# Moving the first pair's second residual sum from the Pool engine to the Vector engine, with the Vector step's tail reordered around it

A Trainium2 kernel in raw Bass, reviewed for correctness before it was run.

## The reference

~~~python
import numpy as np
import jax
import jax.numpy as jnp
def _softmax(x, axis=-1):
    return jax.nn.softmax(x, axis=axis)
def _gelu(x):
    return jax.nn.gelu(x, approximate=True)
def _silu(x):
    return jax.nn.silu(x)
def _sigmoid(x):
    return jax.nn.sigmoid(x)
def _layernorm(x, axis=-1, eps=1e-05):
    m = jnp.mean(x, axis=axis, keepdims=True)
    v = jnp.var(x, axis=axis, keepdims=True)
    return (x - m) / jnp.sqrt(v + eps)
def _scatter_add(tgt, idx, src, axis=0):
    return tgt.at[idx].add(src)
def _segment_sum(src, seg, n):
    return jax.ops.segment_sum(src, seg, n)
kernel_name = 'mk_seq_postln_d1_jaxref_r2_eff1e5'
def setup_inputs(seed: int=0):
    np.random.seed(seed)
    _w = jnp.asarray
    def _L0_attn_setup():
        import jax, jax.numpy as jnp
        import numpy as np
        import math
        NUM_RFS = 512
        DIM = 512
        OUT_DIM = 512
        B, S = (4, 1024)
        def _rfs(xw, ab, AB, gs):
            dot_products = jnp.einsum('...d,rd->...r', xw, ab[:, None] * gs)
            correction = (0.5 * jnp.sum(xw * xw, axis=-1))[..., None] * (ab * ab)
            return 1.0 / math.sqrt(NUM_RFS) * AB * jnp.exp(dot_products - correction)
        key = jax.random.key(seed)
        k1, k2, k3, k4 = jax.random.split(key, 4)
        x = jax.random.normal(k1, (B, S, DIM), dtype=jnp.float32) * 0.03
        input_weights = jax.random.normal(k2, (OUT_DIM, DIM), dtype=jnp.float32) * 0.03
        xis = jax.random.uniform(k3, (NUM_RFS,), dtype=jnp.float32) * 0.5
        proj_matrix = jax.random.normal(k4, (NUM_RFS, DIM), dtype=jnp.float32)
        return {'x': x, 'input_weights': input_weights, 'xis': xis, 'proj_matrix': proj_matrix}
    _L0_attn_in = _L0_attn_setup()
    def _L0_ffn_setup():
        import jax, jax.numpy as jnp
        import numpy as np
        INPUT_SIZE = 512
        OUTPUT_SIZE = 512
        key = jax.random.key(seed)
        kx, kt, kp, ktn, kpn = jax.random.split(key, 5)
        x = jax.random.normal(kx, (8, 1024, INPUT_SIZE), dtype=jnp.float32)
        theta = jax.random.normal(kt, (INPUT_SIZE, OUTPUT_SIZE), dtype=jnp.float32) * 0.02
        phi = jax.random.normal(kp, (INPUT_SIZE, OUTPUT_SIZE), dtype=jnp.float32) * 0.02
        theta_noise = jax.random.normal(ktn, (INPUT_SIZE, OUTPUT_SIZE), dtype=jnp.float32) * 0.01
        phi_noise = jax.random.normal(kpn, (INPUT_SIZE, OUTPUT_SIZE), dtype=jnp.float32) * 0.01
        return {'x': x, 'theta': theta, 'phi': phi, 'theta_noise': theta_noise, 'phi_noise': phi_noise}
    _L0_ffn_in = _L0_ffn_setup()
    _d = {'L0_attn_x': _L0_attn_in['x'], 'L0_attn_input_weights': _L0_attn_in['input_weights'], 'L0_attn_xis': _L0_attn_in['xis'], 'L0_attn_proj_matrix': _L0_attn_in['proj_matrix'], 'L0_ffn_theta': _L0_ffn_in['theta'], 'L0_ffn_phi': _L0_ffn_in['phi'], 'L0_ffn_theta_noise': _L0_ffn_in['theta_noise'], 'L0_ffn_phi_noise': _L0_ffn_in['phi_noise']}
    _x0 = _d['L0_attn_x']
    _d['L0_attn_x'] = jax.random.normal(jax.random.fold_in(jax.random.key(seed), 1), (4, 2048, 512), dtype=_x0.dtype)
    del _x0
    return _d
def reference(L0_attn_x, L0_attn_input_weights, L0_attn_xis, L0_attn_proj_matrix, L0_ffn_theta, L0_ffn_phi, L0_ffn_theta_noise, L0_ffn_phi_noise):
    def _L0_attn_ref(x, input_weights, xis, proj_matrix):
        import jax, jax.numpy as jnp
        import numpy as np
        import math
        NUM_RFS = 512
        DIM = 512
        OUT_DIM = 512
        B, S = (4, 1024)
        def _rfs(xw, ab, AB, gs):
            dot_products = jnp.einsum('...d,rd->...r', xw, ab[:, None] * gs)
            correction = (0.5 * jnp.sum(xw * xw, axis=-1))[..., None] * (ab * ab)
            return 1.0 / math.sqrt(NUM_RFS) * AB * jnp.exp(dot_products - correction)
        ab = xis
        AB = jnp.exp(xis)
        weights = _rfs(input_weights, ab, AB, proj_matrix)
        feats = _rfs(x, ab, AB, proj_matrix)
        return jnp.einsum('bsr,or->bso', feats, weights)
    def _L0_ffn_ref(x, theta, phi, theta_noise, phi_noise):
        import jax, jax.numpy as jnp
        import numpy as np
        INPUT_SIZE = 512
        OUTPUT_SIZE = 512
        real = jnp.einsum('bti,io->bto', x, jnp.cos(theta + theta_noise))
        imag = jnp.einsum('bti,io->bto', x, jnp.sin(phi + phi_noise))
        return jnp.sqrt(real * real + imag * imag)
    x = L0_attn_x
    x = _layernorm(x + _L0_attn_ref(x, L0_attn_input_weights, L0_attn_xis, L0_attn_proj_matrix), axis=-1)
    x = _layernorm(x + _L0_ffn_ref(x, L0_ffn_theta, L0_ffn_phi, L0_ffn_theta_noise, L0_ffn_phi_noise), axis=-1)
    return x
_drawn_inputs = setup_inputs
def setup_inputs(seed=0):
    import zlib
    import numpy as np
    out = dict(_drawn_inputs(seed))
    spreads = {}
    factors = {'L0_ffn_theta': 8.0, 'L0_ffn_theta_noise': 8.0}
    for name, (base, spread) in spreads.items():
        noise = np.random.default_rng([zlib.crc32(name.encode()), seed]).standard_normal(out[name].shape)
        drawn = base * np.exp(spread * noise) if base else spread * noise
        out[name] = jnp.asarray(drawn.astype(out[name].dtype))
    for name, factor in factors.items():
        out[name] = (out[name] * factor).astype(out[name].dtype)
    return out
~~~

## The kernel before

This version passed the check below.

Parts that the change does not touch are left out, as marked.

~~~python
from contextlib import ExitStack
import numpy as np
import concourse.bass as bass
from concourse import mybir
P = 128
ALU = mybir.AluOpType
ACT = mybir.ActivationFunctionType
F32 = mybir.dt.float32
F32R = mybir.dt.float32r
EPS = 1e-5
TWO_PI_A = 6.28125
TWO_PI_B = float(np.float32(2 * np.pi - TWO_PI_A))
ROUNDER = 1.5 * 2.0**23
PI_INSIDE = float(np.nextafter(np.float32(np.pi), np.float32(0)))
HALF_PI = float(np.float32(np.pi / 2))
def build(nc, xT, x, wT, xis, gsT, theta, phi, theta_noise, phi_noise, out):
    T, D = x.shape
    R = gsT.shape[1]
    O = wT.shape[1]
    B = 512
    NB = T // B
    C = D // P
    H = C // 2
    Q = H * P
# ... lines 25 to 29 left out
    turned_dram = [nc.dram_tensor(f"turned_pair_{p}", (2 * D, P), F32, kind="Internal").ap() for p in range(2)]
    norms_dram = [nc.dram_tensor(f"token_norms_{k}", (B,), F32, kind="Internal").ap() for k in range(2)]
    with ExitStack() as ctx:
        sb = lambda name, shape, dt=F32: ctx.enter_context(nc.sbuf_tensor(name, shape, dt))
        def sb_two_views(name, shape):
            with nc.sbuf_tensor(f"plain_{name}", shape, F32) as plain:
                pass
            return sb(name, shape, F32R), plain
        bank = lambda name: ctx.enter_context(nc.psum_tensor(name, [P, 512], F32))
        sem = lambda name: ctx.enter_context(nc.semaphore(name))
# ... lines 40 to 92 left out
        AB = sb("AB", [P, C])
# ... lines 94 to 164 left out
        WARM_UP = 9
        TURN_CREDIT = 2
        SQUARE_CREDIT = 2 * C
        STORE_CREDIT = 16
        PHASE_ORDER = [(j, part) for js in (range(H), range(H, C)) for part in range(2) for j in js]
        PHASE_ORDER_FIRST = [(j, part) for part in range(2) for j in range(C)]
        PLAIN = 2
        PAIRED_ORDER = [(0, "M1"), (0, "M7"), (0, "M2"), (0, "M6"), (0, "M4"), (0, "M5"), (1, "M1"),
                        (0, "M3"), (1, "M7"), (1, "M6"), (1, "M2"), (1, "M5"), (1, "M4"), (1, "M3")]
        SPLIT_ORDER = [(0, "M1"), (0, "M7"), (0, "M2"), (0, "M6"), (0, "M4"), (0, "M5"), (0, "M3")]
        ALONE_ORDER = ["M1", "M7", "M6", "M2", "M5", "M4", "M3"]
        QUARTERS = len(ALONE_ORDER)
        JOIN_ORDER = ["V", "C11", "C22", "C21"]
        JOINS = len(JOIN_ORDER)
        HALF_SUMS = ["S1", "S2", "S3", "S4"]
        QUARTER_SUMS = ["T1", "T4", "T3", "T2"]
        SUMS_ORDER = ["T1", "T3", "T2", "T4"]
# ... lines 182 to 190 left out
        NORMS_ON_PE = 2
        norm_ps = [turn_ps[1], token_ps[0]]
        FIRST_EXPONENTS = [(0, 0), (0, 1), (0, 2), (1, 0), (0, 3), (1, 1), (1, 2), (1, 3)]
        first_phase_ps = [token_ps, turn_ps + project_ps]
        wide_project_ps = project_ps + turn_ps
        BANKS = [{"sum": four[0], "M7": four[1], "M2": four[2], "M4": four[3]} for four in (token_ps, wide_project_ps)]
# ... lines 197 to 278 left out
            fetch_norms(4, 0)
            for slot in range(2):
                step(PLAIN + slot, slot, True, moved=True, behind_plain=(slot == 0))
            with sp.Fori(2, NB // 2 - 1) as pair:
                for slot in range(2):
                    step(pair * 2 + slot, slot, True, moved=True)
            step(NB - 2, 0, False, moved=True)
            last = NB - 1
            store_squares(last, 0, last_squares)
            fetch_halves(last, 0, last_raw)
            store_squares(last, 1, last_squares)
            fetch_halves(last, 1, last_raw)
            store_out(last - 1, 0)
            store_out(last - 1, 1)
            store_out(last - 1, 2)
            store_out(last - 1, 3)
            for n, i in enumerate((1, 0)):
                sp.wait_ge(out_made, C * (NB - 1) + n + 1)
                sp.dma_start(out_tiles[NB - 1][i], o_tile[:, i, :]).then_inc(out_stored[i], 16)
            sp.wait_ge(last_out_made, 1)
            sp.dma_start(out_tiles[NB - 1][2], z[:, 0, :]).then_inc(last_stored, 16)
            sp.wait_ge(last_stored, 32)
            for k in range(2):
                sp.wait_ge(out_stored[k], STORE_CREDIT + 16 * (NB * C // 2 - 1))
        @block.gpsimd
        def _(pool):
            pool.memset(norm_col[:, :, :], 0.0).then_inc(columns_cleared, 1)
            pool.memset(neg_half[:, :], -0.5).then_inc(exponent_set, 1)
            pool.memset(eps[:, :], EPS).then_inc(exponent_set, 1)
            pool.memset(minus_one[:, :], -1.0).then_inc(exponent_set, 1)
            pool.memset(root_d[:, :], float(D)**0.5).then_inc(exponent_set, 1)
            pool.memset(ident[:, :], 0.0).then_inc(ident_made, 1)
            pool.wait_ge(ident_made, 1)
            pool.affine_select(out=ident[:, :], in_=ident[:, :], compare_op=ALU.not_equal, fill=1.0,
                               base=0, pattern=[[-1, P]], channel_multiplier=1).then_inc(ident_made, 1)
            for c in range(C):
                pool.wait_ge(wT_hi_made if c else wT_first_hi_made, max(c, 1))
                pool.tensor_tensor(turned(zT_lo, c), z[:, c, :], turned(zT_hi, c).bitcast(F32), ALU.subtract).then_inc(wT_lo_made, 1)
            def add_noise(buf, c, noise, loaded, n):
                pool.wait_ge(loaded[c], 16)
                pool.dma_start(buf[:, c, :], by_chunk(noise)[:, c, :], accum_op=ALU.add).then_inc(noise_added[n + c], 16)
            steps = 0
            def count_turns(angles, whole_turns, c, n, offset):
                nonlocal steps
                angle, turns = angles[:, c, :], whole_turns[:, c, :]
                pool.wait_ge(noise_added[n + c], 16)
                if offset:
                    pool.tensor_scalar(angle, angle, offset, 1.0, ALU.add, ALU.mult).then_inc(trig_step, 1)
                    steps += 1
                    pool.wait_ge(trig_step, steps)
                pool.tensor_scalar(turns, angle, 1.0 / (2 * np.pi), ROUNDER, ALU.mult, ALU.add).then_inc(trig_step, 1)
                steps += 1
                pool.wait_ge(trig_step, steps)
                if n:
                    pool.tensor_scalar(turns, turns, -ROUNDER, -TWO_PI_A, ALU.add, ALU.mult).then_inc(turns_made, 1)
                    return
                pool.tensor_scalar(turns, turns, -ROUNDER, -TWO_PI_A, ALU.add, ALU.mult).then_inc(trig_step, 1)
                steps += 1
                pool.wait_ge(trig_step, steps)
                pool.tensor_tensor(angle, angle, turns, ALU.add).then_inc(turns_made, 1)
            for c in range(C):
                add_noise(theta_angle, c, theta_noise, theta_loaded, 0)
            for c in range(C - 1):
                count_turns(theta_angle, theta_turns, c, 0, HALF_PI)
            for c in range(C):
                add_noise(phi_angle, c, phi_noise, phi_loaded, C)
            def root2(b, j):
                n = C * b + j + 1
                pool.wait_ge(mv2_made, n)
                pool.wait_ge(damp_made, 2 * (b + 1))
                pool.tensor_tensor(var_eps2[:, j:j + 1], mv2[:, j, 1:2], damp[:, j:j + 1], ALU.add).then_inc(var2_made, 1)
                pool.wait_ge(var2_made, n)
                pool.tensor_tensor(rstd2[:, j:j + 1], var_eps2[:, j:j + 1], neg_half[:, 0:1], ALU.pow).then_inc(rstd2_made, 1)
            def make_damp(b, var_made):
                pool.wait_ge(var_made, C * (b - 1) if var_made is mv_made else C * (b + 1))
                pool.tensor_tensor(damp[:, :], mv[:, :, 1], eps[:, :], ALU.add).then_inc(damp_made, 1)
                pool.wait_ge(damp_made, 2 * b + 1)
                pool.tensor_tensor(damp[:, :], damp[:, :], eps[:, :], ALU.mult).then_inc(damp_made, 1)
            def sum_chunks(k, raw):
                pool.wait_ge(sine_made, 4 * C)
                pool.tensor_tensor(chunk_sums[k], raw[:, 0:H, :], raw[:, H:C, :], ALU.add).then_inc(chunk_sums_made, 1)
                pool.wait_ge(chunk_sums_made, 2 * k + 1)
                pool.tensor_tensor(chunk_sums[k][:, 0, :], chunk_sums[k][:, 0, :], chunk_sums[k][:, 1, :],
                                   ALU.add).then_inc(chunk_sums_made, 1)
            def pair_sum(b, p):
                pool.wait_ge(square_done, 2 * C * b + C * p + C + SQUARE_CREDIT)
                pool.tensor_tensor(parts[:, p, :, 0, :], parts[:, p, :, 0, :], parts[:, p, :, 1, :], ALU.add).then_inc(sum_made, 2)
            def pair_residual2(b, p):
                pool.wait_ge(mag_made, C * b + 2 * p + 2)
                pool.tensor_tensor(parts[:, p, :, 0, :], z[:, 2 * p:2 * p + 2, :], parts[:, p, :, 0, :], ALU.add).then_inc(y2_made, 2)
            def pair_scale2(b, p):
                n = C * b + 2 * p + 2
                both = slice(2 * p, 2 * p + 2)
                pool.wait_ge(mv2_made, n)
                pool.wait_ge(damp_made, 2 * b + 2)
                pool.tensor_tensor(var_eps2[:, both], mv2[:, both, 1], damp[:, both], ALU.add).then_inc(var2_made, 2)
                pool.tensor_tensor(neg_mean2[:, both], mv2[:, both, 0], minus_one[:, :], ALU.mult).then_inc(neg_mean2_made, 2)
                pool.wait_ge(var2_made, n)
                pool.tensor_tensor(rstd2[:, both], var_eps2[:, both], neg_half[:, :], ALU.pow).then_inc(rstd2_made, 2)
                pool.wait_ge(rstd2_made, n)
                pool.wait_ge(neg_mean2_made, n - C)
                pool.tensor_tensor(shift2[:, both], neg_mean2[:, both], rstd2[:, both], ALU.mult).then_inc(shift2_made, 2)
            pool.wait_ge(exponent_set, 4)
            count_turns(theta_angle, theta_turns, 3, 0, HALF_PI)
            pool.wait_ge(squares_made, 2 * C)
            pool.wait_ge(xT_lo_made, C)
            for c in range(C):
                count_turns(phi_angle, phi_turns, c, C, 0.0)
            make_damp(0, first_var_made)
            sum_chunks(0, theta_turns)
            sum_chunks(1, phi_turns)
            for j in range(C):
                root2(0, j)
            make_damp(1, first_var_made)
            def step(b, behind_plain=False):
                if not behind_plain:
                    pair_sum(b - 1, 1)
                pair_scale2(b - 1, 0)
                pair_scale2(b - 1, 1)
                make_damp(b, mv_made)
                pair_residual2(b, 0)
            step(PLAIN, behind_plain=True)
            with pool.Fori(PLAIN + 1, NB - 1) as b:
                step(b)
            b = NB - 1
            pair_scale2(b - 1, 0)
            pair_scale2(b - 1, 1)
            make_damp(b, mv_made)
            def residual_tile(n, j):
                pool.wait_ge(mag_made, C * b + n + 1)
                pool.tensor_tensor(parts[:, j // 2, j % 2, 0, :], last_z[:, j, :], parts[:, j // 2, j % 2, 0, :],
                                   ALU.add).then_inc(last_residual_made, 1)
            def scale_tile(n, j, mean_scale):
                one = slice(j, j + 1)
                pool.wait_ge(damp_made, 2 * b + 2)
                pool.tensor_tensor(var_eps2[:, one], mv2[:, j, 1:2], damp[:, one], ALU.add).then_inc(var2_made, 1)
                pool.tensor_tensor(neg_mean2[:, one], mv2[:, j, 0:1], mean_scale, ALU.mult).then_inc(neg_mean2_made, 1)
                pool.wait_ge(var2_made, C * b + n + 1)
                pool.tensor_tensor(rstd2[:, one], var_eps2[:, one], neg_half[:, 0:1], ALU.pow).then_inc(rstd2_made, 1)
                pool.wait_ge(rstd2_made, C * b + n + 1)
                pool.wait_ge(neg_mean2_made, C * (b - 1) + n + 1)
                pool.tensor_tensor(shift2[:, one], neg_mean2[:, one], rstd2[:, one], ALU.mult).then_inc(shift2_made, 1)
            residual_tile(0, 1)
            residual_tile(1, 0)
            for n, j in enumerate((1, 0, 3)):
                pool.wait_ge(mv2_made, C * b + n + 1)
                scale_tile(n, j, minus_one[:, 0:1])
        @block.scalar
        def _(act):
            act.sem_inc(square_done, SQUARE_CREDIT)
            for c in range(C):
                act.dma_start(z[:, c, :], by_chunk(wT)[:, c, :]).then_inc(wT_loaded[c], 16)
            def sum_square(q, j, slot, k):
                n = C * (q - NORMS_ON_PE) + j
                if not (isinstance(q, int) and n == 0):
                    act.wait_ge(sumsq_done, n)
                nc.scalar.activation(unused[:, :], x_tok[:, slot, j, :], ACT.Square,
                                     accum_out=norm_col[:, k, j:j + 1]).then_inc(sumsq_done, 1)
            def square_columns(q, c, src):
                nc.scalar.activation(squares[q][c], src[:, c, :], ACT.Square).then_inc(squares_made, 1)
            def copy_norms(q):
                act.wait_ge(norm_done, q + 1)
                nc.scalar.activation(norm_bc[:, q % 2, :], norm_ps[q][:, :], ACT.Copy).then_inc(norm_copied, 1)
            def round_total(n, made, count):
                act.wait_ge(made, count)
                nc.scalar.activation(total_hi[n], totals[n][:, 0, :], ACT.Copy).then_inc(total_hi_made, 1)
            def split_hi(b, raw):
                if b:
                    act.wait_ge(xT_loaded, 16 * b)
                for c in range(C):
                    if b == 0:
                        act.wait_ge(xT_first_loaded[c], 16)
                    if b == 0 and c == H:
                        round_total(0, squares_summed, 3)
                    nc.scalar.activation(xT_hi[:, c, :], raw[:, c, :], ACT.Copy).then_inc(xT_hi_made, 1)
            for c in range(C):
                act.wait_ge(gs_loaded[c], 16)
                nc.scalar.activation(gs_hi[:, c, :], gs_raw[:, c, :], ACT.Copy).then_inc(gs_hi_made, 1)
                act.wait_ge(wT_loaded[c], 16)
                if c:
                    nc.scalar.activation(turned(zT_hi, c), z[:, c, :], ACT.Copy).then_inc(wT_hi_made, 1)
                square_columns(0, c, z)
            act.wait_ge(xis_loaded, 16)
            nc.scalar.activation(AB[:, :], ab[:, :], ACT.Exp).then_inc(AB_made, 1)
            split_hi(0, xT_first)
            for c in range(C):
                square_columns(1, c, xT_first)
            copy_norms(0)
            def weights(j, n):
                k = n % 2
                act.wait_ge(expo_made, n + 1)
                nc.scalar.activation(W_raw[:, k, :], expo[:, k, :], ACT.Exp, scale=ab[:, j:j + 1]).then_inc(exp_done, 2)
                act.wait_ge(exp_done, 2 * (n + 1))
                act.wait_ge(W_scale_made, 1)
                nc.scalar.activation(W_hi[:, j, :], W_raw[:, k, :], ACT.Copy,
                                     scale=W_scale[:, j:j + 1]).then_inc(W_hi_made, 1)
            def features(n, j, k=None):
                exponents = F_raw[:, j, :] if k is None else expo[:, k, :]
                act.wait_ge(expo_made, n + 1)
                nc.scalar.activation(F_hi[:, j, :], exponents, ACT.Exp, scale=ab[:, j:j + 1]).then_inc(exp_done, 1)
                nc.scalar.activation(F_raw[:, j, :], exponents, ACT.Exp, scale=ab[:, j:j + 1]).then_inc(exp_done, 1)
            for n, (q, j) in enumerate(FIRST_EXPONENTS):
                if q == 0:
                    weights(j, n)
                else:
                    if j == 0:
                        copy_norms(1)
                    features(n, j, n % 2)
            act.wait_ge(project_done, 2 * C)
            act.wait_ge(columns_cleared, 1)
            act.wait_ge(x_loaded[1], 16)
            for j in range(C):
                sum_square(2, j, 1, 0)
            split_hi(1, xT_second)
            def sine(angles, raw, c, hi, n):
                act.wait_ge(angle_made, n + c + 1)
                nc.scalar.activation(hi, angles[:, c, :], ACT.Sin).then_inc(sine_made, 1)
                nc.scalar.activation(raw[:, c, :], angles[:, c, :], ACT.Sin).then_inc(sine_made, 1)
            def cosine(c):
                sine(theta_angle, theta_turns, c, cos_hi[:, c, :], 0)
            def round_columns(h):
                both = slice(H * h, H * h + H)
                nc.scalar.activation(xT_hi[:, both, :], xT_raw[:, both, :], ACT.Copy).then_inc(xT_hi_made, H)
            def token_mean(b, j, scale):
                n = C * b + j
                act.wait_ge(y_made, n + 1)
                if n:
                    act.wait_ge(neg_mean1_made, n)
                nc.scalar.activation(o_tile[:, 0, :], z[:, j, :], ACT.Copy, scale=scale,
                                     accum_out=neg_mean1[:, j:j + 1]).then_inc(neg_mean1_made, 1)
            def first_step():
                def round_turned(j):
                    act.wait_ge(turn_done, j + 1)
                    nc.scalar.activation(turned(zT_hi, j), turn_ps[j % 2][:, :], ACT.Copy).then_inc(zT_hi_made, 1)
                def square(j, part):
                    act.wait_ge(phase_done, PHASE_ORDER_FIRST.index((j, part)) + 1)
                    nc.scalar.activation((re2_first, im2_first)[part][:, j, :], first_phase_ps[part][j][:, :],
                                         ACT.Square).then_inc(square_done, 1)
                def magnitude(j):
                    act.wait_ge(sum_made, j + 1)
                    nc.scalar.activation(mag_first[:, j, :], re2_first[:, j, :], ACT.Sqrt).then_inc(mag_made, 1)
# ... lines 520 to 779 left out
        def _(pe):
# ... lines 781 to 933 left out
            RIGHT = {"M1": quarter(cos_hi, cos_lo, 0), "M2": quarter(cos_hi, cos_lo, H), "M3": quarter(low_sin_hi, low_sin_lo, 0),
                     "M4": quarter_sum("T4"), "M5": quarter_sum("T1"), "M6": quarter_sum("T2"), "M7": quarter_sum("T3")}
            LEFT = {"M1": 0, "M2": 1, "M4": 2, "M5": 3, "M6": 4, "M7": 5, "M3": 6}
            OPENS = ["M1", "M7", "M2", "M4"]
# ... lines 938 to 1012 left out
        def _(dve):
# ... lines 1014 to 1138 left out
            def next_exponent(b, slot, j, banks=project_ps + project_ps):
                if j >= 2:
                    dve.wait_ge(exp_done, 2 * (C * (b + 2) + j - 1))
                exponent(C * (b + 2) + j, j, slot, banks[j], expo[:, j % 2, :])
            def pair_stats2(b, p, i):
                dve.wait_ge(y2_made, C * b + 2 * p + 2)
                nc.vector.bn_stats(stats2[:, 2 * p + i, :], parts[:, p, i, 0, :]).then_inc(stats2_made, 1)
# ... lines 1146 to 1210 left out
            def second_step():
# ... lines 1212 to 1281 left out
                first_norm2(2)
                first_norm2(3)
                split_sums("T2")
                pair_residual2(b, 0)
                split_sums("T4")
                pair_sum(b, 1)
                split_columns(b + 2, 0)
            def pair_sum(b, p):
                dve.wait_ge(square_done, 2 * C * b + C * p + C + SQUARE_CREDIT)
                tt(parts[:, p, :, 0, :], parts[:, p, :, 0, :], parts[:, p, :, 1, :], ALU.add).then_inc(sum_made, 2)
            def pair_residual2(b, p):
                dve.wait_ge(mag_made, C * b + 2 * p + 2)
                tt(parts[:, p, :, 0, :], z[:, 2 * p:2 * p + 2, :], parts[:, p, :, 0, :], ALU.add).then_inc(y2_made, 2)
            def turn_squares(b, p, src=z, squares=turned_squares):
                both = slice(2 * p, 2 * p + 2)
                dve.wait_ge(y_made, C * b + 2 * p + 2)
                nc.vector.transpose(squares[p], src[:, both, :]).then_inc(squares_turned, 1)
            def landed_half_sums(b, p, raws=pair_raw):
                n = 8 * (b - PLAIN) + 4 * p
                raw = raws[p]
                A11, A12, A21, A22 = [raw[:, k * Q:(k + 1) * Q] for k in (0, 1, 6, 2)]
                S1, S2, S3, S4 = [raw[:, (3 + k) * Q:(4 + k) * Q] for k in range(4)]
                dve.wait_ge(halves_landed[p], 48 * (b - PLAIN + 1))
                tt(S1, A22, A21, ALU.add).then_inc(half_sums_made, 1)
                tt(S3, A11, A21, ALU.subtract).then_inc(half_sums_made, 1)
                dve.wait_ge(half_sums_made, n + 1)
                tt(S2, S1, A11, ALU.subtract).then_inc(half_sums_made, 1)
                dve.wait_ge(half_sums_made, n + 3)
                tt(S4, A12, S2, ALU.subtract).then_inc(half_sums_made, 1)
            def split_halves(b, p, his=pair_hi, los=pair_lo, raws=pair_raw):
                dve.wait_ge(halves_hi_made, 2 * (b - PLAIN) + p + 1)
                dve.wait_ge(half_sums_made, 8 * (b - PLAIN) + 4 * p + 4)
                lower(los[p][:, 0:3 * Q], raws[p][:, 0:3 * Q], his[p][:, 0:3 * Q]).then_inc(halves_lo_made, 1)
            def split_half_sums(b, p, his=pair_hi, los=pair_lo, raws=pair_raw):
                dve.wait_ge(half_sums_hi_made, 2 * (b - PLAIN) + p + 1)
                lower(los[p][:, 3 * Q:7 * Q], raws[p][:, 3 * Q:7 * Q], his[p][:, 3 * Q:7 * Q]).then_inc(half_sums_lo_made, 1)
            def join_V(b, p, bank, place, **how):
                dve.wait_ge(U_copied, 2 * (b - PLAIN) + p + 1)
                dve.wait_ge(quarter_done, quarters_done(b, p, "M7", **how))
                tt(place[:, 1, 0, :], BANKS[bank]["M7"][:, :], place[:, 1, 0, :], ALU.add).then_inc(joined, 1)
            def join_C11(b, p, bank, place, **how):
                dve.wait_ge(first_copied, 2 * (b - PLAIN) + p + 1)
                dve.wait_ge(quarter_done, quarters_done(b, p, "M2", **how))
                tt(place[:, 0, 0, :], BANKS[bank]["M2"][:, :], place[:, 0, 0, :], ALU.add).then_inc(joined, 1)
            def join_C22(b, p, bank, place):
                dve.wait_ge(W_copied, 2 * (b - PLAIN) + p + 1)
                tt(place[:, 1, 1, :], BANKS[bank]["M7"][:, :], place[:, 1, 1, :], ALU.add).then_inc(joined, 1)
            def join_C21(b, p, bank, place, **how):
                dve.wait_ge(joined, joins_done(b, p, "V"))
                dve.wait_ge(quarter_done, quarters_done(b, p, "M4", **how))
                tt(place[:, 1, 0, :], BANKS[bank]["M4"][:, :], place[:, 1, 0, :], ALU.add).then_inc(joined, 1)
            def open_step(b, pair, slot, behind_plain=False):
                dve.wait_ge(x_loaded[slot], 16 * (pair + 1))
                if behind_plain:
                    dve.wait_ge(y2_made, C * (b - 1) + 2)
                    residual1(b, slot, 0)
                    pair_stats2(b - 1, 0, 0)
                    residual1(b, slot, 1)
                    turn_squares(b, 0)
                    split_columns(b + 1, 1)
                    pair_stats2(b - 1, 0, 1)
                    pair_stats2_made(b - 1, 0)
                    stats1(b, 0)
                    pair_moments2(0)
                    stats1_made(b, 0)
                    dve.wait_ge(damp_made, 2 * b - 1)
                    moments1(0)
                else:
                    pair_stats2(b - 1, 0, 1)
                    pair_stats2_made(b - 1, 0)
                    residual1(b, slot, 0)
                    pair_moments2(0)
                    stats1(b, 0)
                    stats1_made(b, 0)
                    residual1(b, slot, 1)
                    moments1(0)
                    turn_squares(b, 0)
                pair_residual2(b - 1, 1)
                pair_stats2(b - 1, 1, 0)
                residual1(b, slot, 2)
                pair_stats2(b - 1, 1, 1)
                pair_stats2_made(b - 1, 1)
                stats1(b, 1)
                pair_moments2(1)
                stats1_made(b, 1)
                residual1(b, slot, 3)
                moments1(1)
                turn_squares(b, 1)
                stats1(b, 2)
                stats1_made(b, 2)
                stats1(b, 3)
                moments1(2)
                stats1_made(b, 3)
                dve.wait_ge(norms_loaded, 16 * (b + 2 - NORMS_ON_PE + 1))
                next_exponent(b, slot, 0, wide_project_ps)
                moments1(3)
                next_exponent(b, slot, 1, wide_project_ps)
                landed_half_sums(b, 0)
                split_halves(b, 0)
                next_exponent(b, slot, 2, wide_project_ps)
                split_half_sums(b, 0)
                next_exponent(b, slot, 3, wide_project_ps)
            def step(b, pair, slot, behind_plain=False):
                first, second = parts[:, 0], parts[:, 1]
                open_step(b, pair, slot, behind_plain)
                landed_half_sums(b, 1)
                split_halves(b, 1)
                split_feature_pair(C * (b + 2) + 1, 0)
                split_feature_pair(C * (b + 2) + 3, 1)
                split_half_sums(b, 1)
                join_V(b, 0, 0, first)
                join_C11(b, 0, 0, first)
                join_C22(b, 0, 0, first)
                join_C21(b, 0, 0, first)
                join_V(b, 1, 1, second)
                pair_sum(b, 0)
                join_C11(b, 1, 1, second)
                turn_norms(b + 3, 1 - slot)
                join_C22(b, 1, 1, second)
                join_C21(b, 1, 1, second)
                split_columns(b + 2, 0)
                split_columns(b + 2, 1)
                pair_stats2(b, 0, 0)
            def last_steps():
                e, b = NB - 2, NB - 1
                first, second = parts[:, 0], parts[:, 1]
                open_step(e, NB // 2 - 1, 0)
                def sum_tile(p, i, squares):
                    dve.wait_ge(square_done, 2 * C * b + SQUARE_CREDIT + squares)
                    tile = halves_of(p, True)[:, i]
                    tt(tile[:, 0, :], tile[:, 0, :], tile[:, 1, :], ALU.add).then_inc(sum_made, 1)
                def residual_tile(p, i, n):
                    dve.wait_ge(mag_made, C * b + n + 3)
                    tile = halves_of(p, True)[:, i, 0, :]
                    tt(tile, last_z[:, 2 * p + i, :], tile, ALU.add).then_inc(y2_made, 1)
                def stats_tile(j, made, n):
                    dve.wait_ge(made, n)
                    nc.vector.bn_stats(stats2[:, j, :], halves_of(j // 2, True)[:, j % 2, 0, :]).then_inc(stats2_made, 1)
                def moments_tile(n, j):
                    dve.wait_ge(stats2_made, C * b + n + 1)
                    moments(j, stats2, mv2, mv2_made)
                split_feature_pair(C * (e + 2) + 1, 0)
                split_feature_pair(C * (e + 2) + 3, 1)
                landed_half_sums(e, 1)
                split_halves(e, 1)
                split_half_sums(e, 1)
                join_V(e, 0, 0, first, split=True)
                join_C11(e, 0, 0, first, split=True)
                join_C22(e, 0, 0, first)
                join_C21(e, 0, 0, first, split=True)
                dve.wait_ge(x_loaded[1], 16 * (NB // 2))
                residual1(b, 1, 0, last_z, wide_project_ps)
                stats1(b, 0, last_z)
                pair_sum(e, 0)
                residual1(b, 1, 1, last_z, wide_project_ps)
                turn_squares(b, 0, last_z, last_squares)
                stats1(b, 1, last_z)
                residual1(b, 1, 2, last_z, wide_project_ps)
                pair_stats2(e, 0, 0)
                pair_stats2(e, 0, 1)
                pair_stats2_made(e, 0)
                residual1(b, 1, 3, last_z, wide_project_ps)
                pair_moments2(0)
                turn_squares(b, 1, last_z, last_squares)
                stats1(b, 2, last_z)
                stats1(b, 3, last_z)
                for j in range(C):
                    stats1_made(b, j)
                    moments1(j)
                join_V(e, 1, 0, second, alone=True)
                join_C11(e, 1, 0, second, alone=True)
                landed_half_sums(b, 0, last_raw)
                split_halves(b, 0, last_hi, last_lo, last_raw)
                join_C22(e, 1, 0, second)
                split_half_sums(b, 0, last_hi, last_lo, last_raw)
                join_C21(e, 1, 0, second, alone=True)
                landed_half_sums(b, 1, last_raw)
                pair_sum(e, 1)
                split_halves(b, 1, last_hi, last_lo, last_raw)
                join_V(b, 0, 1, first, alone=True)
                split_half_sums(b, 1, last_hi, last_lo, last_raw)
                join_C11(b, 0, 1, first, alone=True)
                pair_residual2(e, 1)
                join_C22(b, 0, 1, first)
                join_C21(b, 0, 1, first, alone=True)
                pair_stats2(e, 1, 0)
                pair_stats2(e, 1, 1)
                pair_stats2_made(e, 1)
                sum_tile(0, 1, 4)
                pair_moments2(1)
                sum_tile(0, 0, 4)
                join_V(b, 1, 0, last_parts, alone=True)
                join_C11(b, 1, 0, last_parts, alone=True)
                stats_tile(1, last_residual_made, 1)
                moments_tile(0, 1)
                join_C22(b, 1, 0, last_parts)
                join_C21(b, 1, 0, last_parts, alone=True)
                stats_tile(0, last_residual_made, 2)
                moments_tile(1, 0)
                sum_tile(1, 1, 7)
                sum_tile(1, 0, 8)
                residual_tile(1, 1, 0)
                residual_tile(1, 0, 1)
                stats_tile(3, y2_made, C * b + 1)
                moments_tile(2, 3)
                stats_tile(2, y2_made, C * b + 2)
                moments_tile(3, 2)
                dve.wait_ge(last_deviation_made, 1)
                nc.vector.reciprocal(rstd2[:, 2:3], rstd2[:, 2:3]).then_inc(last_root_made, 1)
                normalise(1, 2, z[:, 0, :], last_parts[:, 0, 0, :], last_root_made, mv2, rstd2, last_out_made)
            first_step()
            second_step()
            for slot in range(2):
                step(PLAIN + slot, 1, slot, behind_plain=(slot == 0))
            with dve.Fori(2, NB // 2 - 1) as pair:
                for slot in range(2):
                    step(pair * 2 + slot, pair, slot)
            last_steps()
def kernel(**inputs):
    import concourse.bacc as _bacc
    from concourse.bass_utils import run_bass_kernel_spmd as _run
    x = np.asarray(inputs["L0_attn_x"])
    tokens = x.reshape(-1, x.shape[-1])
    w = np.asarray(inputs["L0_attn_input_weights"])
    gs = np.asarray(inputs["L0_attn_proj_matrix"])
    laid = {
        "xT": tokens.T, "x": tokens, "wT": w.T, "xis": inputs["L0_attn_xis"], "gsT": gs.T,
        "theta": inputs["L0_ffn_theta"], "phi": inputs["L0_ffn_phi"],
        "theta_noise": inputs["L0_ffn_theta_noise"], "phi_noise": inputs["L0_ffn_phi_noise"],
    }
    nc = _bacc.Bacc("TRN2", target_bir_lowering=False, num_devices=1)
    arrays, args = {}, []
    for name, a in laid.items():
        a = np.ascontiguousarray(a)
        arrays[f"in_{name}"] = a
        args.append(nc.dram_tensor(f"in_{name}", a.shape, mybir.dt.from_np(a.dtype), kind="ExternalInput").ap())
    args.append(nc.dram_tensor("out_tokens", tokens.shape, F32, kind="ExternalOutput").ap())
    build(nc, *args)
    r = _run(nc, [arrays], core_ids=[0])
    return r.results[0]["out_tokens"].reshape(x.shape)
~~~

## The change

In the steady steps, the sum `z + magnitude` for the first tile pair was made on GpSimd and then read by VectorE for its statistics. The change makes it on VectorE directly after the joins of the second pair, which removes a cross-engine hop and a slow GpSimd operation from that chain. `pair_stats2(b, 0, 0)` moves between the two `split_columns` calls so that work separates the sum from its reader. The last full step, `e = NB - 2`, gets the same call in `last_steps`.

~~~diff
--- before.py
+++ after.py
@@ -395,9 +395,8 @@
                     pair_sum(b - 1, 1)
                 pair_scale2(b - 1, 0)
                 pair_scale2(b - 1, 1)
                 make_damp(b, mv_made)
-                pair_residual2(b, 0)
             step(PLAIN, behind_plain=True)
             with pool.Fori(PLAIN + 1, NB - 1) as b:
                 step(b)
             b = NB - 1
@@ -1398,11 +1397,12 @@
                 join_C11(b, 1, 1, second)
                 turn_norms(b + 3, 1 - slot)
                 join_C22(b, 1, 1, second)
                 join_C21(b, 1, 1, second)
+                pair_residual2(b, 0)
                 split_columns(b + 2, 0)
+                pair_stats2(b, 0, 0)
                 split_columns(b + 2, 1)
-                pair_stats2(b, 0, 0)
             def last_steps():
                 e, b = NB - 2, NB - 1
                 first, second = parts[:, 0], parts[:, 1]
                 open_step(e, NB // 2 - 1, 0)
@@ -1436,8 +1436,9 @@
                 residual1(b, 1, 1, last_z, wide_project_ps)
                 turn_squares(b, 0, last_z, last_squares)
                 stats1(b, 1, last_z)
                 residual1(b, 1, 2, last_z, wide_project_ps)
+                pair_residual2(e, 0)
                 pair_stats2(e, 0, 0)
                 pair_stats2(e, 0, 1)
                 pair_stats2_made(e, 0)
                 residual1(b, 1, 3, last_z, wide_project_ps)
~~~

## The check

The check is the build for the chip, then a run in the instruction-level simulator with its race detector on. The run must end, and the outputs must be finite and agree with the reference within bounds. The ways it can end:

A. it passes
B. a data race: two accesses to the same memory (SBUF, PSUM or DRAM) that nothing orders, a PSUM bank conflict among them
C. a semaphore race: a wait that different increments can meet, or an increment or clear that is not ordered with a wait and can change what the wait sees
D. deadlock or hang: instructions wait on each other for ever, whether the build finds the cycle, the simulator stops, or the run times out
E. NaN or inf turns up in an output or on the way
F. wrong values: finite, but they differ from the reference by more than the check allows
G. a read of memory that was never written or still holds another tile's data, or an access out of bounds
H. the build refuses the kernel: no space, an operand or instruction that the hardware rules do not allow, or a check of the builder such as low-precision accumulation
I. the chip stops the program with an error

## The review, before the run

With T = 8192 and B = 512, NB = 16 and C = 4. Pool's `step(b)` ran for b = 2 and then for b = 3..14, so it lost thirteen `pair_residual2(b, 0)` calls. VectorE gains them in `step` for b = 2..13 and in `last_steps` for e = 14, also thirteen.

**y2_made counts: safe.** `open_step(b)` brings the count to 4(b-1)+4 through `pair_residual2(b-1, 1)`, and the new call brings it to 4b+2. `pair_stats2(b, 0, *)` waits for 4b+2. After e = 14 the count is 60, and the final tiles wait for 61 and 62. All increments of the moved calls now come from one engine, in order.

**parts and z: safe.** The new call waits on `mag_made` for 4b+2, so the Sqrt result is complete. `residual1(b+1, ...)` overwrites z only after a `pair_stats2` that waited on `y2_made`. `turn_squares` has already waited on `y_made` for the same tiles.

**Deadlock: unlikely.** VectorE now needs magnitude (b, 0) before `split_columns(b + 2, 0)`. Its inputs, the joins and `pair_sum(b, 0)`, come earlier on VectorE. The exponents that need the split columns are read only in `open_step(b+1)`, which already came after this magnitude. The ScalarE body is not shown, so some doubt stays.

**sum_made: safe.** Pool's `pair_sum(b, 1)` still waits on `square_done`. Those squares need the second pair's joins, which finish after VectorE's `pair_sum(b, 0)`.

**mv2 and rstd2: likely safe.** ScalarE must use `shift2` for block b-2 before `parts` is refilled for block b-1. That puts Pool's reads of `mv2` before the next `pair_moments2`.

**mv: least trust.** VectorE writes this single buffer through `moments1(j)`. Pool reads all four tiles in `make_damp`: `pool.tensor_tensor(damp[:, :], mv[:, :, 1], eps[:, :], ALU.add)`. The wait there on `mv_made` orders write before read. The other direction, Pool's read of block b-1 before VectorE's write of block b, also needs an edge.

Before the change that edge was indirect. Pool ran `make_damp(b, mv_made)` and then `pair_residual2(b, 0)`, whose `y2_made` increment VectorE awaited in `pair_stats2(b, 0, ...)` before the next block's `moments1(0)`. The increment now comes from VectorE itself, so waiting on it says nothing about Pool.

The `behind_plain` branch shows what is missing. At b = 2 the preceding residual was already on VectorE, and the code has `dve.wait_ge(damp_made, 2 * b - 1)` before `moments1(0)`. The `else` branch, b = 3..14, has no such wait. `moments1(j)` takes no block number, so it is unlikely to hold a moving wait.

At b = 3, Pool's `make_damp(2)` reads `mv[:, 0, 1]`, while VectorE reaches `moments1(0)` through `y2_made`, `residual1` and statistics. Pool's next signal is `sum_made` from `pair_sum(2, 1)`, which reaches VectorE through `pair_residual2(2, 1)`. That call comes after `moments1(0)`, though it does cover `moments1(1)` to `moments1(3)`. A hidden ScalarE order could conceivably close the gap here.

It cannot in `last_steps`. Between `make_damp(14)` and the moments for block 15, Pool can do only `pair_scale2(14, 0)`, which itself waits for VectorE's `pair_moments2(0)`. `pair_sum(e, 1)` is on VectorE and comes after the moments. So `moments1(0..3)` for block 15 have no edge from Pool's read of block 14.

The Trainium skill's architecture overview says that engines run in parallel and synchronise only through semaphores. Pool would normally have read `mv` long before, so the values would probably be right, but the two accesses are unordered and the race detector should report them.

**Shapes, dtypes, space: safe.** The VectorE helper already exists and ran for p = 1 with the same operand shapes. No new buffer or bank is used, and the arithmetic is the same fp32 sum.

Chances: A 9%, B 82%, C 3%, D 3%, E 0.5%, F 1%, G 0.5%, H 0.5%, I 0.5%.

Forecast: B

## The result

The version failed with a data race.

~~~text
RaceCondition: Single-core race (core 0)
WRITE(mv) without proper synchronization with prior op READ(mv) which is Pool instruction #73, but this WRITE is only synchronized with Pool instructions through #72.
Prior Instruction I-584 :  PL TensorTensor wait:S[mv_made]>=4 out=[dt.float32@damp_set:[[4, 128], [1, 4]]] in=[dt.float32@mv_set+1:[[8, 128], [2, 4]], dt.float32@eps_set:[[4, 128], [1, 4]]] op=AluOpType.add  update:S[damp_made]++1
Current Instruction I-3388 : DVE BNStatsAggregate out=[dt.float32@mv_set:[[8, 128], [1, 2]]] in=[dt.float32@stats_set:[[24, 128], [1, 6]]]  update:S[mv_made]++1
~~~

## The repair

A later version passed the same check. Against the failing version:

~~~diff
--- before.py
+++ after.py
@@ -1346,18 +1346,19 @@
                     dve.wait_ge(damp_made, 2 * b - 1)
                     moments1(0)
                 else:
                     pair_stats2(b - 1, 0, 1)
                     pair_stats2_made(b - 1, 0)
                     residual1(b, slot, 0)
                     pair_moments2(0)
                     stats1(b, 0)
                     stats1_made(b, 0)
+                    dve.wait_ge(damp_made, 2 * b - 1)
                     residual1(b, slot, 1)
                     moments1(0)
                     turn_squares(b, 0)
                 pair_residual2(b - 1, 1)
                 pair_stats2(b - 1, 1, 0)
                 residual1(b, slot, 2)
                 pair_stats2(b - 1, 1, 1)
                 pair_stats2_made(b - 1, 1)
                 stats1(b, 1)
@@ -1440,18 +1441,19 @@
                 pair_residual2(e, 0)
                 pair_stats2(e, 0, 0)
                 pair_stats2(e, 0, 1)
                 pair_stats2_made(e, 0)
                 residual1(b, 1, 3, last_z, wide_project_ps)
                 pair_moments2(0)
                 turn_squares(b, 1, last_z, last_squares)
                 stats1(b, 2, last_z)
                 stats1(b, 3, last_z)
+                dve.wait_ge(damp_made, 2 * b)
                 for j in range(C):
                     stats1_made(b, j)
                     moments1(j)
                 join_V(e, 1, 0, second, alone=True)
                 join_C11(e, 1, 0, second, alone=True)
                 landed_half_sums(b, 0, last_raw)
                 split_halves(b, 0, last_hi, last_lo, last_raw)
                 join_C22(e, 1, 0, second)
                 split_half_sums(b, 0, last_hi, last_lo, last_raw)
~~~

## Which parts matter

Each of these was run through the same check:

- only the part of the repair at lines 1355 to 1355 (from `residual1(b, slot, 1)`) of the failing version: failed with a data race, as before
- only the part of the repair at lines 1449 to 1449 (from `for j in range(C):`) of the failing version: failed with a data race, as before

## Why

The fault is a write-after-read on `mv`, left unordered when `pair_residual2(b, 0)` moved from Pool to VectorE.

**The read.** The message's prior instruction waits for `S[mv_made]>=4`. In `make_damp(b, mv_made)` the wait is `C * (b - 1)`, and with C = 4 that gives b = 2. So it is `pool.tensor_tensor(damp[:, :], mv[:, :, 1], eps[:, :], ALU.add)` for block 2. Its input, `mv_set+1` with step 2 and count 4, is the variance of all four tiles.

**The write.** The current instruction is a `BNStatsAggregate` into `mv_set` at offset 0, two elements wide. That is `moments1(0)`: mean and variance of tile 0. It meets the read at offset 1. After `step(2)`, the next VectorE call that writes tile 0 is in `open_step(3)`, reached from `step(PLAIN + slot, 1, slot, ...)` with slot 1. That call takes the `else` branch.

**The edge that was lost.** Before the change, Pool ran `make_damp(b, mv_made)` and then `pair_residual2(b, 0)`, which increments `y2_made`. VectorE waited for that count, 4b+2, in `pair_stats2(b, 0, ...)` ahead of the next block's `moments1(0)`. Pool's read was therefore covered by a later Pool increment.

After the change VectorE makes that increment itself. The count is still right, but it now says nothing about Pool. In `step(3)` Pool's next data result after `make_damp(2)` is `pair_sum(2, 1)`. VectorE meets that through `pair_residual2(b - 1, 1)`, which follows `moments1(0)` in `open_step`. The tool puts the boundary exactly at the read: VectorE is ordered with Pool through #72, and the read is #73.

The `behind_plain` branch already carried the missing wait, `dve.wait_ge(damp_made, 2 * b - 1)`. For its block, b = 2, the preceding residual was already on VectorE, in `second_step`.

**The first repair line** puts the same wait in the `else` branch. `make_damp(b)` raises `damp_made` to 2b+1 with the instruction that reads `mv`, and to 2b+2 with the second. In step b the wait for 2b-1 = 2(b-1)+1 is met by the reading instruction of block b-1. For b = 3 the value is 5. VectorE runs in order, so the wait also covers tiles 1 to 3.

**The second repair line** guards block 15 in `last_steps`, whose `moments1(j)` calls do not go through `open_step`. There b = 15 and the wait is for 30, the second instruction of `make_damp(14)`. The reading instruction already gives 29, so a wait for 29 should be enough (not run).

Both lines are needed: each alone still failed with a data race. The repair holds nothing else. It is a cure, because the first wait is met by the increment of the very instruction that reads, and the second by an instruction that itself waits for that increment. It does not merely silence the check.

**Not settled.** The messages of the two partial runs are not printed. By the code, the first line alone leaves block 15 against the read of `make_damp(14)`, and the second alone leaves the steady steps. Which wait orders VectorE through #72 is also not shown, because the ScalarE step is left out.

## On a chip

The hazard is real on a chip, since the Trainium skill's overview says engines run in parallel and only semaphores order them, so a late Pool read could take the next block's variance. By the code, Pool's wait is met about a step before the overwrite, and the value enters only as `damp`, scaled by `EPS`. Wrong values would thus probably be rare and small; no run shows them.

## The review in hindsight

The forecast B was right, and so was the place. The deciding step was "The increment now comes from VectorE itself, so waiting on it says nothing about Pool." From there the review compared the two branches of `open_step` and found `dve.wait_ge(damp_made, 2 * b - 1)` in only one of them. It named block 3's `moments1(0)` against `make_damp(2)`, the pair the tool reported. It also named block 15 in `last_steps`, which agrees with the first repair line alone still failing.

One small flaw and one open point remain. "Pool's next signal is sum_made" skips the `damp_made` increments of `make_damp` itself. No VectorE wait in the `else` branch uses them, but they are the signal the repair needed. The review also left open that a hidden ScalarE order might close the gap at block 3; the message shows that none did.

## What to carry to other kernels

When an instruction moves from one engine to another, list every wait on its semaphore and ask what else that wait proved about the old engine's earlier work. The count can stay exact while a write-after-read edge on an unrelated buffer disappears. Look at sibling branches too: a wait present in the branch where the work was already on the new engine may show what the others will need. Then follow every path that writes the buffer, the tail after the loop included, since here each guard alone still raced.
